# A change to a kernel

A Trainium2 kernel in Tile for eight cores. Each change is traced through the code before it is run; then its result is given, and at the end why.

## The inputs

From the reference program:

~~~python
kernel_name = 'mk_decoder_preln_d1_seqx_r4_97a3f2'
~~~

The reference program's inputs, by name, type and shape, before any split over the cores:

~~~text
x: bfloat16 [32, 112, 256]
ctx_1024: bfloat16 [32, 375, 256]
L0_attn_wq: bfloat16 [256, 8, 128]
L0_attn_wk: bfloat16 [256, 8, 128]
L0_attn_wv: bfloat16 [256, 8, 128]
L0_attn_wo: bfloat16 [8, 128, 256]
L0_ffn_w1: bfloat16 [1024, 256]
L0_ffn_b1: bfloat16 [1024]
L0_ffn_w2: bfloat16 [256, 1024]
L0_ffn_b2: bfloat16 [256]
~~~

## The kernel

This version passes the check below.

~~~python
import ml_dtypes
import numpy as np
import concourse.bass as bass
from concourse import mybir
BF = mybir.dt.bfloat16
F16 = mybir.dt.float16
F32 = mybir.dt.float32
I32 = mybir.dt.int32
ACT = mybir.ActivationFunctionType
ALU = mybir.AluOpType
AX = mybir.AxisListType
PSUM = bass.MemoryType.PSUM
NB, T, M, H, D, S2, F = 4, 112, 256, 8, 128, 375, 1024
SKEW, PREP = (0, 2, 4, 6), 3
G1 = 2.0 * 0.7978845608028654
G2 = 0.7978845608028654 * 0.044715
def input_shard_spec():
    return {
        "x": (("core_a", "core_b", "hbm"), None, None),
        "ctx_1024": (("core_a", "core_b", "hbm"), None, None),
    }
def _consts():
    parts, at = {}, 0
    pos = np.arange(T, dtype=np.float64)
    fr = 2500.0 ** (-np.arange(64, dtype=np.float64) / 64)
    rad = (pos[None, :] * fr[:, None]).astype(np.float32)
    cos = np.tile(np.cos(rad), (2, 1))
    sin = np.tile(np.sin(rad), (2, 1))
    parts["cos"] = cos
    parts["sin"] = np.concatenate([sin, -sin], axis=1)
    parts["eye"] = np.eye(128, dtype=np.float32)
    i = np.arange(128)
    m = np.where(i[None, :T] > i[:, None], np.float32(-1e30), np.float32(0))
    parts["mask"] = np.tile(m, (1, 4))
    blk = np.zeros((128, 2), np.float32)
    blk[:64, 0] = 1
    blk[64:, 1] = 1
    parts["blk"] = blk
    bs = np.zeros((128, 4, T), np.float32)
    for c in range(4):
        bs[c, c] = 1
    bs[4] = 1
    parts["bsel"] = bs.reshape(128, -1)
    sel = np.zeros((128, 4, 128), np.float32)
    for k in range(8):
        sel[k, k // 2, (k % 2) * 64:(k % 2) * 64 + 64] = 1
    parts["sel"] = sel.reshape(128, -1)
    parts["ones"] = np.ones((128, 128), np.float32)
    where = {}
    for k, v in parts.items():
        where[k] = (at, v.shape[1])
        at += v.shape[1]
    return np.concatenate(list(parts.values()), axis=1).astype(ml_dtypes.bfloat16), where
def kernel(tc, ins, outs):
    nc = tc.nc
    out = outs[0]
    table, where = _consts()
    ctab = nc.inline_tensor(table)
    with (
        tc.tile_pool(name="cst", bufs=1) as cst,
        tc.tile_pool(name="wk", bufs=NB) as wk,
        tc.tile_pool(name="ps", bufs=1, space=PSUM) as ps,
    ):
        x = cst.tile([T, NB, M], BF, name="x")
        nc.sync.dma_start(out=x[:], in_=ins["x"].rearrange("b t m -> t b m"))
        ct = cst.tile([128, table.shape[1]], BF, name="ct")
        nc.scalar.dma_start(out=ct[:], in_=ctab[:, :])
        wq = cst.tile([128, 2, H, D], BF, name="wq")
        wkk = cst.tile([128, 2, H, D], BF, name="wkk")
        wv = cst.tile([128, 2, H * D], BF, name="wv")
        nc.sync.dma_start(out=wq[:], in_=ins["L0_attn_wq"].rearrange("(c p) h d -> p c h d", c=2))
        nc.sync.dma_start(out=wkk[:], in_=ins["L0_attn_wk"].rearrange("(c p) h d -> p c h d", c=2))
        nc.sync.dma_start(out=wv[:], in_=ins["L0_attn_wv"].rearrange("(c p) h d -> p c (h d)", c=2))
        wqp = cst.tile([128, 2, 2, H, 64], BF, name="wqp")
        wkp = cst.tile([128, 2, 2, H, 64], BF, name="wkp")
        for d, w in ((wqp, wq), (wkp, wkk)):
            for e in range(2):
                nc.vector.tensor_copy(d[:, :, e], w[:, :, :, e * 64:(e + 1) * 64])
        cx = cst.tile([125, NB, 3, M], BF, name="cx")
        nc.sync.dma_start(out=cx[:], in_=ins["ctx_1024"].rearrange("b (c p) m -> p b c m", p=125))
        wo = cst.tile([128, H, M], BF, name="wo")
        nc.sync.dma_start(out=wo[:], in_=ins["L0_attn_wo"].rearrange("h d m -> d h m"))
        w1 = cst.tile([128, 8, M], BF, name="w1")
        nc.sync.dma_start(out=w1[:], in_=ins["L0_ffn_w1"].rearrange("(c p) i -> p c i", p=128))
        w2 = cst.tile([128, 2, F], BF, name="w2")
        nc.sync.dma_start(out=w2[:], in_=ins["L0_ffn_w2"].rearrange("(c p) f -> p c f", p=128))
        b1 = cst.tile([4, 2, 128], BF, name="b1")
        nc.sync.dma_start(out=b1[:], in_=ins["L0_ffn_b1"].rearrange("(g c p) -> c g p", g=2, c=4))
        b2 = cst.tile([1, M], BF, name="b2")
        nc.sync.dma_start(out=b2[:], in_=ins["L0_ffn_b2"].rearrange("(o m) -> o m", o=1))
        def C(name, rows=128):
            a, w = where[name]
            return ct[0:rows, a:a + w]
        eye = C("eye")
        eyeT = eye[0:T, 0:T]
        cosb = C("cos").unsqueeze(1).broadcast_to([128, 8, T])
        sinb = C("sin").rearrange("p (e t) -> p e t", e=2).unsqueeze(1).broadcast_to([128, 4, 2, T])
        mask = C("mask", T)
        blk, bsel, ones = C("blk"), C("bsel", 5), C("ones")
        sel = C("sel").rearrange("p (k m) -> p k m", k=4)
        rTs = [cst.tile([128, T], BF, name="rT%d" % i) for i in range(NB)]
        for r in rTs:
            nc.gpsimd.memset(r[:], 0.0)
        eyef = cst.tile([2, 2], F32, name="eyef")
        nc.vector.tensor_copy(eyef[:], eye[0:2, 0:2])
        nhalf = cst.tile([128, 1], F32, name="nhalf")
        nc.vector.memset(nhalf[:], -0.5)
        def bank(shape, dt=F32):
            return ps.tile(shape, dt, tag="p", bufs=8, name="p")
        mm = nc.tensor.matmul
        def quant(dst, src, shape, back, tag, eng):
            a = wk.tile(shape, BF, tag=tag + "a", bufs=1, name="qa_" + tag)
            nc.vector.tensor_scalar(a[:], src, -2.0, 127.0 / 64, ALU.max, ALU.min)
            f = wk.tile(shape, F16, tag=tag + "f", bufs=1, name="qf_" + tag)
            eng.tensor_scalar(f[:], a[:], 64.0, 1536.0, ALU.mult, ALU.add)
            eng.tensor_scalar(dst, f[:], -1536.0, back, ALU.add, ALU.mult)
        w1T = cst.tile([128, 2, F], BF, name="w1T")
        w2T = cst.tile([128, 8, M], BF, name="w2T")
        b1r = cst.tile([5, 2, 128], BF, name="b1r")
        corr = cst.tile([2, M], BF, name="corr")
        def prep_ffn():
            w1q = cst.tile([128, 8, M], BF, name="w1q")
            quant(w1q[:], w1[:], [128, 8, M], 1.0 / 64, "w", nc.gpsimd)
            w2q = cst.tile([128, 2, F], BF, name="w2q")
            quant(w2q[:], w2[:], [128, 2, F], 1.0 / 64, "w", nc.gpsimd)
            nc.vector.memset(b1r[:], 128.0)
            quant(b1r[0:4], b1[:], [4, 2, 128], 0.25, "b1", nc.vector)
            b2q = cst.tile([1, M], BF, name="b2q")
            quant(b2q[:], b2[:], [1, M], 0.25, "b2", nc.vector)
            yield
            for ic in range(2):
                p = bank([128, 8, 128], BF)
                for c in range(8):
                    nc.tensor.transpose(p[:, c, :], w1q[:, c, ic * 128:(ic + 1) * 128], eye)
                nc.vector.tensor_copy(w1T[:, ic, :], p[:].rearrange("p c f -> p (c f)"))
                yield
            for g in range(2):
                p = bank([128, 4, 2, 128], BF)
                for c in range(4):
                    for oc in range(2):
                        f0 = (g * 4 + c) * 128
                        nc.tensor.transpose(p[:, c, oc, :], w2q[:, oc, f0:f0 + 128], eye)
                nc.vector.tensor_copy(w2T[:, g * 4:(g + 1) * 4, :], p[:].rearrange("p c o f -> p c (o f)"))
                yield
            n128 = cst.tile([128, 2], BF, name="n128")
            nc.vector.memset(n128[:], -128.0)
            p = bank([2, M], F32)
            for c in range(8):
                mm(p[:], n128[:], w2T[:, c, :], start=(c == 0), stop=False)
            mm(p[:], ones[0:1, 0:2], b2q[:], start=False, stop=True)
            hi = cst.tile([2, M], BF, name="hi")
            lo = cst.tile([2, M], BF, name="lo")
            nc.vector.tensor_copy(hi[:], p[:])
            nc.vector.tensor_tensor(lo[:], p[:], hi[:], ALU.subtract)
            nc.vector.tensor_scalar(hi[:], hi[:], eyef[0:2, 0:1], None, ALU.mult)
            nc.vector.scalar_tensor_tensor(corr[:], lo[:], eyef[0:2, 1:2], hi[:], ALU.mult, ALU.add)
            yield
        mv1 = cst.tile([T, NB, 2], F32, name="mv1")
        xT = cst.tile([128, NB, 2, T], BF, name="xT")
        def transpose_x(dst, src, clip=None):
            p = bank([128, 2, T], BF)
            for c in range(2):
                nc.tensor.transpose(p[:, c, :], src[:, c * 128:(c + 1) * 128], eyeT)
            if clip is None:
                nc.vector.tensor_copy(dst, p[:])
            else:
                nc.vector.tensor_scalar(dst, p[:], clip, None, ALU.max)
        def ln_stats(xin, div):
            st = wk.tile([T, 6], F32, tag="st", name="st")
            nc.vector.bn_stats(st[:], xin)
            mv = wk.tile([T, 2], F32, tag="mv", name="mv")
            nc.vector.bn_aggr(mv[:], st[:])
            ve = wk.tile([T, 1], F32, tag="ve", name="ve")
            nc.vector.tensor_scalar(ve[:], mv[:, 1:2], 1e-5, 1.0 / div, ALU.add, ALU.mult)
            rs = wk.tile([T, 1], F32, tag="rs", name="rs")
            nc.gpsimd.tensor_tensor(rs[:], ve[:], nhalf[0:T], ALU.pow)
            return mv, rs
        def project(b, w, name, u, eo, sq):
            p = bank([128, 2, 2, T], F32)
            for pp in range(2):
                pr = u * 2 + pp
                for e in range(2):
                    for c in range(2):
                        mm(p[:, pp, e, :], w[:, c, e, 2 * pr:2 * pr + 2, :].rearrange("p h d -> p (h d)"),
                           xT[:, b, c, :], start=(c == 0), stop=(c == 1))
            nc.scalar.copy(eo[:, u * 2:u * 2 + 2], p[:])
            nc.scalar.square(sq[:, u * 2:u * 2 + 2], p[:])
        def batch(b, mine):
            st = wk.tile([T, 6], F32, tag="st", name="st")
            nc.vector.bn_stats(st[:], x[:, b, :])
            nc.vector.bn_aggr(mv1[:, b, :], st[:])
            xc = wk.tile([T, M], BF, tag="xc", bufs=2, name="xc")
            nc.vector.tensor_scalar(xc[:], x[:, b, :], mv1[:, b, 0:1], None, ALU.subtract)
            transpose_x(xT[:, b], xc)
            yield
            ss = None
            tabs = []
            for n, w in ((1, wkp), (0, wqp)):
                nm_ = "qk"[n]
                eo = wk.tile([128, 4, 2, T], BF, tag="eo" + nm_, bufs=2, name="eo" + nm_)
                sq = wk.tile([128, 4, 2, T], BF, tag="sq" + nm_, bufs=2, name="sq" + nm_)
                project(b, w, nm_, 0, eo, sq)
                yield
                project(b, w, nm_, 1, eo, sq)
                A = wk.tile([128, 4, 2, T], BF, tag="A" + nm_, bufs=3, name="A")
                B = wk.tile([128, 4, 2, T], BF, tag="B" + nm_, bufs=2, name="B")
                nc.gpsimd.tensor_tensor(B[:], eo[:], sinb, ALU.mult)
                nc.vector.tensor_tensor(A[:].rearrange("p a e t -> p (a e) t"),
                                        eo[:].rearrange("p a e t -> p (a e) t"), cosb, ALU.mult)
                tabs.append((A, B, sq))
                yield
            (Ak, Bk, sqk), (Aq, Bq, sqq) = tabs
            nc.vector.tensor_tensor(Ak[:], Ak[:], Bk[:, :, ::-1, :], ALU.add)
            Q = wk.tile([128, 4, 2, T], BF, tag="Q", bufs=3, name="Q")
            nc.gpsimd.tensor_tensor(Q[:], Aq[:], Bq[:, :, ::-1, :], ALU.add)
            ss = bank([T, 2, H], F32)
            for n, s in ((1, sqk), (0, sqq)):
                for pr in range(4):
                    for e in range(2):
                        mm(ss[:, n, 2 * pr:2 * pr + 2], s[:, pr, e, :], blk, start=(e == 0), stop=(e == 1))
            yield
            xs = wk.tile([T, 17], F32, tag="xs", name="xs")
            ep = wk.tile([T, 1], F32, tag="ep", name="ep")
            nc.vector.tensor_scalar(xs[:, 16:17], mv1[:, b, 1:2], 1e-5, None, ALU.add)
            nc.vector.tensor_scalar(ep[:], xs[:, 16:17], 128e-6, None, ALU.mult)
            nc.vector.tensor_scalar(xs[:, 0:16], ss[:].rearrange("p a h -> p (a h)"), ep[:], None, ALU.add)
            y = wk.tile([T, 17], F32, tag="y", name="y")
            t = wk.tile([T, 17], F32, tag="t", name="t")
            nc.vector.tensor_scalar(y[:].bitcast(I32), xs[:].bitcast(I32), 1, None, ALU.logical_shift_right)
            nc.vector.tensor_scalar(y[:].bitcast(I32), y[:].bitcast(I32), -1.0, float(0x5F3759DF), ALU.mult, ALU.add)
            rb = wk.tile([T, 8], BF, tag="rb", name="rb")
            y2 = wk.tile([T, 17], F32, tag="y2", name="y2")
            for it in range(2):
                nc.vector.tensor_tensor(t[:], y[:], y[:], ALU.mult)
                nc.vector.scalar_tensor_tensor(t[:], t[:], -0.5, xs[:], ALU.mult, ALU.mult)
                if it == 0:
                    nc.vector.scalar_tensor_tensor(y[:], t[:], 1.5, y[:], ALU.add, ALU.mult)
                else:
                    nc.vector.scalar_tensor_tensor(rb[:], t[:, 8:16], 1.5, y[:, 8:16], ALU.add, ALU.mult)
                    nc.vector.scalar_tensor_tensor(y2[:], t[:], 1.5, y[:], ALU.add, ALU.mult)
            p = bank([8, T], BF)
            nc.tensor.transpose(p[:], rb[:], eyeT)
            rT = rTs[b]
            nc.scalar.copy(rT[0:8], p[:])
            p = bank([128, 4, T], F32)
            for pr in range(4):
                mm(p[:, pr, :], sel[:, pr, :], rT[:], start=True, stop=True)
            rr = wk.tile([128, 4, T], BF, tag="rr", bufs=2, name="rr")
            nc.scalar.copy(rr[:], p[:])
            K = wk.tile([128, 4, 2, T], BF, tag="K", bufs=3, name="K")
            nc.vector.tensor_tensor(K[:], Ak[:], rr[:].unsqueeze(2).broadcast_to([128, 4, 2, T]), ALU.mult)
            yield
            V = wk.tile([T, H, D], BF, tag="V", name="V")
            for hf in range(2):
                p = bank([T, 512], F32)
                for c in range(2):
                    mm(p[:], xT[:, b, c, :], wv[:, c, hf * 512:(hf + 1) * 512], start=(c == 0), stop=(c == 1))
                nc.scalar.activation(V[:].rearrange("p h d -> p (h d)")[:, hf * 512:(hf + 1) * 512], p[:],
                                     ACT.Copy, scale=y2[:, 16:17])
            yield
            nm = wk.tile([T, 2, 4], F32, tag="nm", name="nm")
            bias = wk.tile([T, 2, 4], F32, tag="bias", name="bias")
            P = wk.tile([T, 2, 4, T], BF, tag="P", name="P")
            sm = wk.tile([T, 2, 4], F32, tag="sm", name="sm")
            ri = wk.tile([T, 2, 4], F32, tag="ri", name="ri")
            rq = y2[:, 0:8].rearrange("p (a b) -> p b a", b=2)
            banks = []
            for par in range(2):
                p = bank([T, 4, T], F32)
                r0 = par * 64
                mm(p[:].rearrange("p a t -> p (a t)"), eyeT, mask, start=True, stop=False)
                for pr in range(4):
                    for e in range(2):
                        mm(p[:, pr, :], Q[r0:r0 + 64, pr, e, :], K[r0:r0 + 64, pr, e, :], start=False,
                           stop=(pr == 3 and e == 1))
                banks.append(p)
            for par in range(2):
                p = banks[par]
                nc.vector.tensor_reduce(nm[:, par, :], p[:], AX.X, ALU.max, negate=True)
                nc.vector.tensor_tensor(bias[:, par, :], nm[:, par, :], rq[:, par, :], ALU.mult)
                for pr in range(4):
                    nc.scalar.activation(P[:, par, pr, :], p[:, pr, :], ACT.Exp, bias=bias[:, par, pr:pr + 1],
                                         scale=y2[:, 2 * pr + par:2 * pr + par + 1],
                                         accum_out=sm[:, par, pr:pr + 1])
                nc.vector.reciprocal(ri[:, par, :], sm[:, par, :])
                nc.gpsimd.tensor_tensor(P[:, par], P[:, par], ri[:, par, :].unsqueeze(2).broadcast_to([T, 4, T]),
                                        ALU.mult)
                yield
            p = bank([T, 2, 4, T], BF)
            for par in range(2):
                for pr in range(4):
                    nc.tensor.transpose(p[:, par, pr, :], P[:, par, pr, :], eyeT)
            PT = wk.tile([T, 2, 4, T], BF, tag="PT", bufs=2, name="PT")
            nc.vector.tensor_copy(PT[:], p[:])
            yield
            OT = wk.tile([128, H, T], BF, tag="OT", bufs=3, name="OT")
            for hf in range(2):
                p = bank([128, 4, T], F32)
                for k in range(4):
                    h = hf * 4 + k
                    mm(p[:, k, :], V[:, h, :], PT[:, h % 2, h // 2, :], start=True, stop=True)
                nc.scalar.copy(OT[:, hf * 4:hf * 4 + 4, :], p[:])
            p = bank([T, M], F32)
            for h in range(H):
                mm(p[:], OT[:, h, :], wo[:, h, :], start=(h == 0), stop=(h == H - 1))
            x1 = wk.tile([T, M], F32, tag="x1", name="x1")
            nc.vector.tensor_tensor(x1[:], p[:], x[:, b, :], ALU.add)
            yield
            p = bank([128, 2, 3, 128], BF)
            for hc in range(2):
                for c in range(3):
                    nc.tensor.transpose(p[:, hc, c, 0:125], cx[:, b, c, hc * 128:(hc + 1) * 128], eye[0:125, 0:125])
            cT = cst.tile([128, 2, 3, 125], BF, name="cT%d" % b)
            nc.vector.tensor_copy(cT[:], p[:, :, :, 0:125])
            mv, rs = ln_stats(x1[:], 1.0)
            xn = wk.tile([T, M], BF, tag="xn", bufs=2, name="xn")
            nc.vector.tensor_scalar(xn[:], x1[:], mv[:, 0:1], rs[:], ALU.subtract, ALU.mult)
            xnT = wk.tile([128, 2, T], BF, tag="xnT", name="xnT")
            transpose_x(xnT[:], xn)
            yield
            p = bank([125, 3, T], F32)
            for c in range(3):
                for hc in range(2):
                    mm(p[:, c, :], cT[:, hc, c, :], xnT[:, hc, :], start=(hc == 0), stop=(hc == 1))
            h2 = wk.tile([125, 3, T], BF, tag="h2", bufs=2, name="h2")
            nc.scalar.square(h2[:], p[:])
            nc.vector.tensor_scalar(h2[:], h2[:], G2, G1 / 2, ALU.mult, ALU.add)
            z = wk.tile([125, 3, T], BF, tag="z", bufs=2, name="z")
            nc.vector.tensor_tensor(z[:], p[:], h2[:], ALU.mult)
            th = wk.tile([125, 3, T], BF, tag="th", bufs=2, name="th")
            nc.scalar.activation(th[:], z[:], ACT.Tanh)
            g = wk.tile([125, 3, T], BF, tag="g", bufs=2, name="g")
            nc.vector.scalar_tensor_tensor(g[:], th[:], 1.0, p[:], ALU.add, ALU.mult)
            yield
            p2 = bank([T, M], F32)
            for c in range(3):
                mm(p2[:], g[:, c, :], cx[:, b, c, :], start=(c == 0), stop=(c == 2))
            x2 = wk.tile([T, M], F32, tag="x2", name="x2")
            nc.vector.scalar_tensor_tensor(x2[:], p2[:], 0.5, x1[:], ALU.mult, ALU.add)
            yield
            mv, rs16 = ln_stats(x2[:], 256.0)
            nmean = wk.tile([T, 1], F32, tag="nmean", name="nmean")
            nc.vector.tensor_scalar(nmean[:], mv[:, 0:1], -1.0, None, ALU.mult)
            fb = wk.tile([T, 1], F32, tag="fb", name="fb")
            nc.vector.tensor_scalar(fb[:], rs16[:], nmean[:], 1536.0, ALU.mult, ALU.add)
            xf = wk.tile([T, M], F16, tag="xf", bufs=2, name="xf")
            nc.vector.tensor_scalar(xf[:], x2[:], rs16[:], fb[:], ALU.mult, ALU.add)
            xr = wk.tile([T, M], BF, tag="xr", bufs=2, name="xr")
            nc.vector.tensor_scalar(xr[:], xf[:], 1663.0, 1536.0, ALU.min, ALU.subtract)
            xqT = wk.tile([128, 2, T], BF, tag="xqT", name="xqT")
            transpose_x(xqT[:], xr, -128.0)
            yield
            hq = wk.tile([128, 8, T], BF, tag="hq", bufs=2, name="hq")
            for g in range(2):
                p = bank([128, 4, T], F32)
                mm(p[:].rearrange("p c t -> p (c t)"), b1r[:, g, :], bsel, start=True, stop=False)
                for c in range(4):
                    for ic in range(2):
                        f0 = (g * 4 + c) * 128
                        mm(p[:, c, :], w1T[:, ic, f0:f0 + 128], xqT[:, ic, :], start=False, stop=(c == 3 and ic == 1))
                nc.vector.tensor_scalar(hq[:, g * 4:g * 4 + 4, :], p[:], 128.0, 255.0, ALU.max, ALU.min)
            yield
            p = bank([T, M], F32)
            mm(p[:], ones[0:2, 0:T], corr[:], start=True, stop=False)
            for c in range(8):
                mm(p[:], hq[:, c, :], w2T[:, c, :], start=False, stop=(c == 7))
            nc.vector.scalar_tensor_tensor(mine, p[:], 1.0 / 16, x2[:], ALU.mult, ALU.add)
            yield
        mine = [cst.tile([T, M], BF, name="mine%d" % b) for b in range(NB)]
        every = [cst.tile([T, 8, M], BF, name="every%d" % b) for b in range(NB)]
        todo = sorted([(SKEW[b], b, batch(b, mine[b][:])) for b in range(NB)] + [(PREP, NB, prep_ffn())],
                      key=lambda v: v[:2])
        while todo:
            at, b, g = todo.pop(0)
            try:
                next(g)
            except StopIteration:
                continue
            todo.append((at + 1, b, g))
            todo.sort(key=lambda v: v[:2])
        with tc.collective(replica_groups=[list(range(8))], shared_outs=[e[:] for e in every], sems=NB) as cc:
            for b in range(NB):
                inc = cc.remote_dma_broadcast_einops(every[b][:], mine[b][:], remote_sem=cc.sems[b],
                                                     repeat="R p f -> S p R f")
                cc.wait_inc(cc.sems[b], inc, acquire=[every[b][:]])
        for b in range(NB):
            nc.sync.dma_start(out=out.rearrange("(r b) t m -> b t r m", b=NB)[b], in_=every[b][:])
~~~

## The check

Each version is built for the chip and then run in the instruction-level simulator with its race detector on. The run must end, and the outputs must be finite and agree with the reference within bounds. A version can fail by a data race, a semaphore race, a deadlock, NaN or inf, wrong values, a read of memory that it has not written, or a refusal by the build. The simulator fills memory that was never written with NaN and refuses most reads of bytes that still belong to an earlier tile. Tile gives a tile its slot at its first write; tiles of one tag take their slots in the order in which the code first writes them, while other ready work may be reordered; a deadlock over slots is found when the kernel is built.

## Change 1, to the kernel above

~~~diff
--- before.py
+++ after.py
@@ -11,7 +11,7 @@
 AX = mybir.AxisListType
 PSUM = bass.MemoryType.PSUM
 NB, T, M, H, D, S2, F = 4, 112, 256, 8, 128, 375, 1024
-SKEW, PREP = (0, 2, 4, 6), 3
+SKEW, PREP = (0, 0, 0, 0), 6
 G1 = 2.0 * 0.7978845608028654
 G2 = 0.7978845608028654 * 0.044715
 def input_shard_spec():
~~~

### Trace

1. The diff has one hunk. `SKEW` goes from `(0, 2, 4, 6)` to `(0, 0, 0, 0)`, and `PREP` goes from 3 to 6. Both feed only the `todo` list, so the order in which the generators emit code changes. No tile shape, pool tag, `bufs`, index or semaphore line changes. The pools affected are those whose order of first writes moves: PSUM tag `p` (8 slots) and the `wk` tags with 2 or 3 slots for four batches.

2. New emission order. `todo` sorts by `(at, b)`, and each `next(g)` re-enters the generator at `at + 1`. With all starts at 0, round 0 emits stage 0 of batches 0, 1, 2, 3; round 1 emits their stage 1; and so on. `prep_ffn` (b = 4) enters at round 6, after the four batches of that round. Its outputs `w1T`, `w2T`, `b1r` and `corr` are needed by the batches only at the FFN stages, which come after 6 + 5 rounds. Counting batch yields puts the `hq` stage at round 15, so the order of writes before reads holds there.

3. Stages of one batch, up to the statistics:
   - s0: `xc` and one `p` bank for `transpose_x`.
   - s1: `project(..., 0, ...)` for k, one `p`.
   - s2: `project(..., 1, ...)` for k, one `p`, then `A` and `B`.
   - s3 and s4: the same for q, one `p` each.
   - s5: Ak and Q sums, then `ss = bank([T, 2, H], F32)`, one `p`, whose matmuls read `sqk` and `sqq`.

   A project tile is 2·2·112·4 = 1792 bytes, so one bank.

4. Question: does `xc`, with `bufs=2`, block round 0? Batch 2's `xc` waits for batch 0's transposes, which are already emitted and need only `eye` and a `p` bank. Those banks are released by the copy into `xT`. All four s0 banks drain, so this one closes.

5. Question: does `eok`, with `bufs=2`, block? Batch 2's first write, `nc.scalar.copy(eo[:, ...], p[:])` in s1, waits for batch 0's `eok`. Its last readers are the A and B products of batch 0's s2. That s2 needs one more `p` and slots of `Ak` and `Bk`, all free at that point, and other ready work may move ahead of the blocked copy. `eok` alone therefore resolves.

6. Question: does `sqk`, also `bufs=2`, resolve the same way? Batches 0 and 1 take its two slots in s1. Their readers are `mm(ss[:, n, ...], s[:, pr, e, :], blk, ...)` in s5, so a slot frees only after batch 0's s5. Batch 2's first write, `nc.scalar.square(sq[...], p[:])` in s1, must wait for that. This square also reads `p`, so batch 2's s1 bank stays held, and batch 3's with it.

7. Banks of tag `p`, in code order, after s0 has drained:
   - s1: batches 0 and 1 release theirs after copy and square; batches 2 and 3 hold 2.
   - s2: batches 0 and 1 release; batches 2 and 3 write the second half of the same blocked `sqk`, so 4 are held.
   - s3: `sqq` has two slots as well, taken by batches 0 and 1 until s5; batches 2 and 3 hold, so 6 are held.
   - s4: batches 0 and 1 use the two remaining banks and release them; batches 2 and 3 take them, so 8 are held.

   The matmuls of batches 2 and 3 need only `xT` and weights, so nothing prevents those banks from being claimed.

8. Round 5 begins with batch 0's `ss`, the next first write of tag `p`. It comes after batch 3's s4 tile in the tag's order, so it cannot overtake. All 8 banks are held by squares of batches 2 and 3. Those wait for `sqk` and `sqq` slots, which free only after batch 0's `ss` matmuls. The cycle is: `ss` of batch 0 → a `p` bank → a square of batch 2 → `sqk` of batch 0 → `ss` of batch 0.

9. Could anything outside the cycle free a bank? `prep_ffn` is emitted in round 6, later in tag order. Reordering of other work cannot help, since both the bank and the `sq` slot are tied to code order. With the old skew, batch 2's s1 fell in round 5, after batch 0's s5, because the sort puts b = 0 first; that explains why the earlier order drained.

10. Remaining places: `bufs=3` tags such as `Q` and `K` come later and add only further waits. Collective and output lines are unchanged. The PSUM size is untouched: the Trainium skill's PSUM page gives 8 banks of 2 KiB per partition, exactly the 8 slots counted.

11. Weighing: the slot cycle does not depend on timing, since it follows from tag order and counts of 8 and 2. It should be met while the kernel is built, before any value is computed. The forecast is a deadlock over slots.

Verdict before the run: it deadlocks (chance of passing: 4 in 100).

### Result

The version deadlocked.

~~~text
concourse.bass_interp.DeadlockException: Deadlock detected!
Tile sqk_221 (needed by I-232, InstActivation from kernel.py::187) is waiting for a slot of tag 'sqk' (without tag= or offset=, a tile's tag is its name) of pool 'wk' (bufs=2); all of that tag's slots are held by sqk_195, sqk_208.
Tile A_302 (needed by I-305, InstTensorTensor from kernel.py::208) is waiting for a slot of tag 'Ak' of pool 'wk' (bufs=3); all of that tag's slots are held by A_257, A_272, A_287.
Tile sqq_333 (needed by I-344, InstActivation from kernel.py::187) is waiting for a slot of tag 'sqq' (without tag= or offset=, a tile's tag is its name) of pool 'wk' (bufs=2); all of that tag's slots are held by sqq_307, sqq_320.
Tile p_421 (needed by I-422, InstMatmult from kernel.py::220) is waiting for a slot of tag 'p' (without tag= or offset=, a tile's tag is its name) of pool 'ps' (bufs=8); all of that tag's slots are held by p_222, p_235, p_276, p_291, p_334, p_347, p_388, p_403.
Tile Q_479 (needed by I-480, InstTensorTensor from kernel.py::215) is waiting for a slot of tag 'Q' (without tag= or offset=, a tile's tag is its name) of pool 'wk' (bufs=3); all of that tag's slots are held by Q_419, Q_439, Q_459.
If the tiles on a line above must be live at the same time, raise bufs= for their tag or give some of them another tag.
Core 0, ins I-245, InstActivation from kernel.py::187 deadlocked waiting for instruction I-232, InstActivation from kernel.py::187 to start in instruction I-245
Core 0, ins I-301, InstActivation from kernel.py::187 deadlocked waiting for instruction I-232, InstActivation from kernel.py::187 to start in instruction I-301
Core 0, ins I-423, InstMatmult from kernel.py::220 deadlocked waiting for instruction I-422, InstMatmult from kernel.py::220 to start in instruction I-423
Core 0, ins I-424, InstMatmult from kernel.py::220 deadlocked waiting for instruction I-423, InstMatmult from kernel.py::220 to start in instruction I-424
[cut]
~~~

## Trying a fix

Steps 6 to 8 found it: sqk_221, needed by I-232, waits for sqk_195 and sqk_208; sqq_333 waits likewise; p_421, needed by I-422, finds all eight banks held. The A_302 and Q_479 lines follow from this. The `sq` tags need a slot per batch.

~~~diff
--- before.py
+++ after.py
@@ -199,5 +199,5 @@
                 nm_ = "qk"[n]
                 eo = wk.tile([128, 4, 2, T], BF, tag="eo" + nm_, bufs=2, name="eo" + nm_)
-                sq = wk.tile([128, 4, 2, T], BF, tag="sq" + nm_, bufs=2, name="sq" + nm_)
+                sq = wk.tile([128, 4, 2, T], BF, tag="sq" + nm_, bufs=NB, name="sq" + nm_)
                 project(b, w, nm_, 0, eo, sq)
                 yield
~~~

With four slots each, no square waits for an `ss` matmul, so project banks drain. The fourth `Ak` waits for batch 0's `K`, the fourth `Q` for its scores; neither wait holds a bank. Later `PT` and `hq` waits hold at most two and four banks. Four added tiles of 1792 bytes bring the count to about 202 KiB of 208 KiB per partition. A miscounted space total or a hidden later slot cycle is the remaining risk. Chance of passing: 88 in 100.

The patched version passed the check.

The run confirms that the patch cures the build's deadlock and fits; it was not run on a chip. The interleaving of change 1 stays; the cost is four more tiles of SBUF. "The `sq` tags need a slot per batch" is too strong: by count, raising either tag alone leaves four banks held and a bank for batch 0's `ss`. The one edit raises both, so neither is proven necessary, and neither smaller edit was run.

## Why change 1 failed

A tag's first writes keep code order, as the check states, and a slot frees only after its last reader. A writer that waits for a slot of one tag keeps the slots of other tags that it reads. Under the old `SKEW`, batches 2 and 3 opened stage 1 in rounds 5 and 7, just after stage 5 of batches 0 and 1 in the same rounds, so each two-slot `sq` tag was being freed before its next tile was asked for.

On a chip. The build stops while the instructions are being ordered, so no program exists and nothing reaches a chip.

The trace in hindsight. Steps 6 to 8 decided it, and the run of the patched version bears them out. Step 5's doubt about `eok` is settled too: that tag is not among the waiting tiles.

Step 2 is false in "the `hq` stage at round 15": counting yields, round 15 is the `xqT` stage and `hq` is in round 16; the conclusion stands. Step 1's list of affected tags is false: each `wk` tag with 2 or 3 slots has one tile per batch, first written in batch order 0 to 3 under either `SKEW`, so its own order does not move; only its place relative to other tags does. Besides `p`, the tags whose own order moves are `st`, `mv`, `ve` and `rs`, which have 4 slots and are written two or three times per batch. Nothing turned on it. Step 10 is false for `Q` in "such as `Q` and `K` come later": `Q` is written in stage 5 before `ss`. `Ak` was not weighed there. Both keep three slots in the patched version, which passed, so neither wait closes a cycle by itself.

To carry over. When a change alters how generators interleave, find for each tag with fewer slots than tiles which stage frees a slot, and count how many slots of other tags, PSUM banks included, its blocked writers hold before that stage is emitted.
